# A change to a kernel

A Trainium2 kernel in raw Bass. Each change is traced through the code before it is run; then its result is given, and at the end why.

## The inputs

From the reference program:

~~~python
kernel_name = 'mk_adaln_ffn_d1_seqx_r8_26a2a9'
~~~

The reference program's inputs, by name, type and shape:

~~~text
x: float32 [32, 32, 256]
itok_B_0_7: int32 [32]
L0_cond_Wg: float32 [256, 1024]
L0_cond_Wu: float32 [256, 1024]
L0_cond_Wd: float32 [1024, 256]
L0_cond_Ag: float32 [8, 256, 16]
L0_cond_Bg: float32 [8, 16, 1024]
L0_cond_Au: float32 [8, 256, 16]
L0_cond_Bu: float32 [8, 16, 1024]
L0_cond_Ad: float32 [8, 1024, 16]
L0_cond_Bd: float32 [8, 16, 256]
L0_ffn_ln_w: float32 [256]
L0_ffn_ff_ln_w: float32 [256]
L0_ffn_wq: float32 [256, 2048]
L0_ffn_wk: float32 [256, 512]
L0_ffn_wv: float32 [256, 512]
L0_ffn_wo: float32 [2048, 256]
L0_ffn_wg: float32 [256, 16]
L0_ffn_w1: float32 [16, 256, 256]
L0_ffn_w3: float32 [16, 256, 256]
L0_ffn_w2: float32 [16, 256, 256]
~~~

## The kernel

This version passes the check below. Parts that the changes do not touch are left out, as marked.

~~~python
from contextlib import ExitStack
import numpy as np
import concourse.bass as bass
from concourse import mybir
ALU = mybir.AluOpType
ACT = mybir.ActivationFunctionType
F32 = mybir.dt.float32
F32R = mybir.dt.float32r
BF16 = mybir.dt.bfloat16
I32 = mybir.dt.int32
U32 = mybir.dt.uint32
AX = mybir.AxisListType
P = 128
SEQ = 32
D = 256
KD = D // P
T = 1024
NT = T // P
SPT = P // SEQ
GROUP = 512
NG = T // GROUP
TPG = GROUP // P
# ... lines 23 to 28 left out
HEADS, KVH, HD = 32, 8, 64
QPK = HEADS // KVH
KVP = KVH // 2
HALF = KVH * SPT // 2
QKC = (HEADS + KVH) * HD // GROUP
NE, TOPK = 16, 4
EPS = 1e-5
SCALE = 1.0 / 8.0
WG, WU, BG, BU, WD, AD, MCOLS = 0, 256, 512, 640, 768, 1024, 1152
# ... lines 38 to 49 left out
HXR, XSR, YR, NACC = 4, 8, 6, 3
ROWS_DVE = NT - 2
TOP, INDEX, FLOATS, HIT, SEL, COUNT = 1, 2, 3, 4, 5, 6
W13, W13_LO, WCOLS, W2COLS = 0, KD * 2 * D, KD * 4 * D, KD * D
# ... lines 54 to 56 left out
def build(nc, x, seq_adapter, cond_head, cond_w, qkv_w, wo_w, gate_w, expert_w, norms, consts, ff_row, route_tab, out):
    with ExitStack() as ctx:
        cursor = [nc.sbuf_base + 31 & ~31]
        def sb(name, shape, dt=F32):
            size = mybir.dt.size(dt) * int(np.prod(shape[1:]))
            t = nc.alloc_sbuf_tensor_at(name, shape, dt, offset=cursor[0])
            cursor[0] += size + 31 & ~31
            assert cursor[0] <= nc.sbuf_usable_end, (name, cursor[0], nc.sbuf_usable_end)
            return t
        def pair(name, shape):
            return sb(name + "_hi", shape, F32R), sb(name + "_lo", shape, F32R)
        def sem(name):
            return ctx.enter_context(nc.semaphore(name))
        def ps(name, shape):
            return ctx.enter_context(nc.psum_tensor(name, shape, F32))
        resid = sb("resid", [P, NT, D])
        ident = sb("ident", [P, P])
# ... lines 74 to 84 left out
        rstd1 = sb("rstd1", [P, NT])
# ... lines 86 to 99 left out
        xa_parts = [pair("xa0", [P, 2, GROUP]), None]
        xa = sb("xa", [P, 2, GROUP])
        xT[1] = pair("xT1", [P, KD, GROUP])
        xa_parts[1] = pair("xa1", [P, 2, GROUP])
        da_hi, da_lo = pair("da", [P, GROUP])
        silu_g = sb("silu_g", [P, 2, GROUP])
        act = sb("act", [P, 2, GROUP])
# ... lines 107 to 120 stand in the diff
        top8 = sb("top8", [P, NT, 8])
# ... lines 122 to 129 stand in the diff
        sel = sb("sel", [P, NT, NE], BF16)
# ... lines 131 to 136 stand in the diff
        v_blk = sb("v_blk", [P, 2, KVH, SPT, HD], F32R)
        probs_at = cursor[0]
        pT_hi, pT_lo = pair("pT", [P, KVH, P])
        shared = probs_end = cursor[0]
        cursor[0] = probs_at
        o_rows = sb("o_rows", [P, SPT, KVP, P])
        assert cursor[0] == shared
        qc = sb("qc", [P, 2, GROUP])
        qs = sb("qs", [P, 2, GROUP])
        qr = sb("qr", [P, QKC, GROUP])
        shared = cursor[0]
# ... lines 148 to 159 stand in the diff
        acc_rows = [nc.alloc_sbuf_tensor_at(f"acc_rows{i}", [P, NT, D], F32, offset=qkv_at + 4 * i * NT * D) for i in range(NACC)]
        cursor[0] = qkv_at + 4 * NE * WCOLS
        msilu = sb("msilu", [P, D])
        mact = sb("mact", [P, 2, D])
        mactT = sb("mactT", [P, KD * P])
        cursor[0] = probs_end
        ew2 = sb("ew2", [P, NE, W2COLS])
        xs = nc.alloc_sbuf_tensor_at("xs", [P, XSR, ROW], F32, offset=staging_at)
        assert XSR * ROW <= 2 * MCOLS
        y = sb("y", [P, YR, D])
        xsT_hi, xsT_lo = pair("xsT", [P, 2, KD * P])
        tab = sb("tab", [1, RCOLS])
        ends = sb("ends", [1, NE])
        full = sb("full", [1, NE, CAP - 1])
# ... lines 174 to 186 left out
        ringA = ps("ringA", [P, 2, GROUP])
        ringT = ps("ringT", [P, 2, GROUP])
        wide = ps("wide", [P, 4, GROUP])
# ... lines 190 to 201 left out
        xT_full, xT_hi_done, xT_lo_done = sem("xT_full"), sem("xT_hi_done"), sem("xT_lo_done")
        xa_full, xa_masked = sem("xa_full"), sem("xa_masked")
# ... lines 204 to 210 stand in the diff
        c_full = sem("c_full")
        meansq1_done, shifted1_done, rstd1_done = sem("meansq1_done"), sem("shifted1_done"), sem("rstd1_done")
# ... lines 213 to 217 left out
        qk_full, qk_read, qk_roped = sem("qk_full"), sem("qk_read"), sem("qk_roped")
        kT_zero, blocks_zero, v_spread = sem("kT_zero"), sem("blocks_zero"), sem("v_spread")
# ... lines 220 to 222 left out
        prob_done, zsum_done, zinv_done = sem("prob_done"), sem("zsum_done"), sem("zinv_done")
        pT_full, pT_hi_done, pT_lo_done = sem("pT_full"), sem("pT_hi_done"), sem("pT_lo_done")
        o_full, o_normed = sem("o_full"), sem("o_normed")
        oT_full, oT_hi_done, oT_lo_done = sem("oT_full"), sem("oT_hi_done"), sem("oT_lo_done")
# ... lines 227 to 229 left out
        route_ready, fill_ready, fill_out, ffw_in, tab_in = (sem(n) for n in ("route_ready", "fill_ready", "fill_out", "ffw_in", "tab_in"))
        acc_set, id_set = sem("acc_set"), sem("id_set")
        FILLS, ACC_SETS = 9, NACC + 1
# ... lines 233 to 239 left out
        hx_out = [sem(f"hx_out{i}") for i in range(HXR)]
# ... lines 241 to 269 left out
        def wait(eng, semaphore, value):
            if isinstance(value, int) and value <= 0:
                return
            eng.wait_ge(semaphore, value)
# ... lines 274 to 279 left out
        def attn_bank(t):
            return wide[:, 3, D:2 * D] if isinstance(t, int) and t == 0 else ringT[:, 1, D:2 * D]
# ... lines 282 to 286 left out
        down_bank = [wide[:, i, 0:D] for i in range(2)]
        xs_bank = [wide[:, 2 + i, 0:KD * P] for i in range(2)]
        act_bank = [ringA[:, i, 0:KD * P] for i in range(2)]
        def turned(c, part, qT):
            if c > 0:
                return [(qT[:, c - 1, :, :].rearrange("p s (g q) -> p g s q", g=QPK),
                         ringT[:, c % 2, :].rearrange("p (g s q) -> p g s q", g=QPK, s=SPT))]
            bank = ringT[:, 0, :].rearrange("p (a s k) -> p a s k", a=KVP, s=SPT)
            rows = [slice(j * HD, (j + 1) * HD) for j in range(2)]
            return [(kT_blk[row, :, :, part, j, :], bank[row, :, :, :]) for j, row in enumerate(rows)]
        def o_turned(a, oT):
            return (oT[:, a * QPK:(a + 1) * QPK, :].rearrange("p g (s q) -> p g s q", s=SPT),
                    ringT[:, a % 2, :].rearrange("p (s g q) -> p g s q", s=SPT, g=QPK))
        def lo_part(lo, full, hi):
            return dict(out=lo, in0=full, in1=hi.bitcast(F32), op=ALU.subtract)
        block = ctx.enter_context(nc.Block())
        @block.sync
        def _(sp):
            def raw(n, src, cols):
                wait(sp, lo_done, n - 1)
# ... lines 307 to 396 left out
        def _(pool):
# ... lines 398 to 411 left out
            def split(n):
# ... lines 413 to 416 left out
                pool.tensor_tensor(**lo_part(lo, staging[:, n % 2, 0:hi.shape[-1]], hi)).then_inc(lo_done, 1)
# ... lines 418 to 425 left out
            def row_scales(g):
# ... lines 427 to 430 left out
                pool.tensor_tensor(rstd1[:, cols], shifted1[:, cols],
                                   cst[:, C_EXP:C_EXP + 1].broadcast_to([P, TPG]), ALU.pow).then_inc(rstd1_done, 1)
            pool.wait_ge(powers_set, 2)
            row_scales(0)
# ... lines 435 to 441 stand in the diff
                wait(pool, qkT_full, QKC * t)
                cos = qc[:, c % 2, :].rearrange("p (h f d) -> p h f d", f=2, d=HD // 2)
                sin = qs[:, c % 2, :].rearrange("p (h f d) -> p h f d", f=2, d=HD // 2)
                rot = qr[:, c, :].rearrange("p (h f d) -> p h f d", f=2, d=HD // 2)
                for f in range(2):
                    last = pool.tensor_tensor(rot[:, :, f, :], cos[:, :, f, :], sin[:, :, 1 - f, :], ALU.add)
                last.then_inc(qk_roped, 1)
            def shift(t, half):
                pool.wait_ge(zmax_done, 2 * t + half + 1)
# ... lines 451 to 453 left out
            def moe_rows(t):
                if t == 0:
                    pool.wait_ge(ffw_in, 16)
                if t >= HXR:
                    pool.wait_ge(hx_out[t % HXR], 16 * TOPK * (t // HXR))
# ... lines 459 to 472 left out
            def scatter(m, k):
                if k == 0:
                    pool.wait_ge(slot_done, m + 1)
                    pool.wait_ge(id_set, m + 1)
                    if m < ROWS_DVE:
                        pool.wait_ge(h2_ready, m + 1)
                    else:
                        pool.wait_ge(last_rows, m - ROWS_DVE + 1)
                    pool.wait_ge(gates_done, m + 1)
                    if m == 0:
                        pool.wait_ge(fill_out, 16 * FILLS)
                pool.indirect_dma_start(out=rows_dram, out_offset=bass.IndirectOffsetOnAxis(slot[:, m, k:k + 1], 0),
                                        in_=hx[:, m % HXR, :], in_offset=None, bounds_check=SLOTS + P - 1
                                        ).then_inc(hx_out[m % HXR], 16)
# ... lines 487 to 526 left out
            def gates(m):
                pool.wait_ge(ginv_done, m + 1)
                pool.tensor_tensor(hx[:, m % HXR, WT:WT + NE], picked[:, m, :], ginv[:, m:m + 1].broadcast_to([P, NE]),
                                   ALU.mult).then_inc(gates_done, 1)
            def send(m):
                gates(m)
                for k in range(TOPK):
                    scatter(m, k)
# ... lines 535 to 540 left out
            pool.tensor_tensor(wg_f[:, :, :], staging[:, n % 2, 0:KD * NE].rearrange("p (k n) -> p k n", k=KD),
                               cst[:, C_FF:C_FF + KD].unsqueeze(2).broadcast_to([P, KD, NE]), ALU.mult).then_inc(wg_scaled, 1)
# ... lines 543 to 546 left out
            pool.tensor_tensor(**lo_part(wg_lo[:, :, :], wg_f[:, :, :], wg_hi[:, :, :])).then_inc(lo_done, 1)
            attend(1, moe=False)
            attend(2)
            for t in range(3, NT - 2):
                attend(t)
# ... lines 552 to 561 stand in the diff
            send(t - 2)
            pick(t - 1)
            send(t - 1)
            moe_rows(t)
            pick(t)
            send(t)
            pool.wait_ge(acc_set, 16 * ACC_SETS)
            for b in range(NBLK):
                pool.wait_ge(y_done, b + 1)
                wait(pool, y_out[b % NACC], 16 * (b // NACC))
# ... lines 572 to 576 left out
        def _(act_e):
            def copy(out, in_, scale=None):
                if scale is None:
                    return act_e.activation(out, in_, ACT.Copy)
                return act_e.activation(out, in_, ACT.Copy, scale=scale)
# ... lines 582 to 590 left out
            def hidden(s):
                act_e.wait_ge(pair_full, s + 1)
                wait(act_e, act_done, s - 1)
                act_e.activation(silu_g[:, s % 2, :], gu[s % 2][0], ACT.Silu).then_inc(silu_done, 1)
                act_e.wait_ge(act_done, s + 1)
                wait(act_e, act_used, s - 1)
                copy(act_hi[:, s % 2, :], act[:, s % 2, :]).then_inc(act_hi_done, 1)
            def rows_out(g):
                act_e.wait_ge(c_full, g + 1)
                for i in range(TPG):
                    rows = wide[:, i // 2, (i % 2) * D:(i % 2 + 1) * D]
                    copy(resid[:, g * TPG + i, :], rows)
                    wait(act_e, meansq1_done, g * TPG + i)
                    act_e.activation(xa[:, 1, 0:D], rows, ACT.Square, scale=D ** -0.5,
                                     accum_out=meansq1[:, g * TPG + i:g * TPG + i + 1]).then_inc(meansq1_done, 1)
            def kl_hi(moe, attn):
                if moe is not None:
                    wait(act_e, logit_full, moe)
                    copy(h2T_hi[:, :, :].rearrange("p k n -> p (k n)"), kl_bank(moe)[:, 0:KD * P]).then_inc(h2T_hi_done, 1)
                if attn is not None:
                    for k in range(KD):
                        last = copy(hT_hi[:, k, :], attn_bank(attn)[:, k * P:(k + 1) * P],
                                    cst[:, C_LN + k:C_LN + k + 1])
# ... lines 614 to 620 stand in the diff
                act_e.wait_ge(x1_done, t + 1)
                act_e.wait_ge(meansq1_done, NT) if isinstance(t, int) and t == 0 else wait(act_e, meansq2_done, t)
                act_e.activation(squares[:, :], resid[:, t, :], ACT.Square, scale=D ** -0.5,
                                 accum_out=meansq2[:, t:t + 1]).then_inc(meansq2_done, 1)
            def turned_hi(t, chunks_):
                for c in chunks_:
                    act_e.wait_ge(qkT_full, QKC * t + c + 1)
                    for dst, src in turned(c, 0, qT_hi):
                        last = copy(dst, src)
                    last.then_inc(qkT_hi_done, 1)
            def outputs_hi(t, a):
                act_e.wait_ge(oT_full, KVP * t + a + 1)
                copy(*o_turned(a, oT_hi)).then_inc(oT_hi_done, 1)
            def exponentials(t):
                for half in range(2):
                    act_e.wait_ge(z_shifted, 2 * t + half + 1)
                    zv = z[:, half * 2:half * 2 + 2, :, :].rearrange("p a n k -> p (a n k)")
                    act_e.activation(zv, zv, ACT.Exp).then_inc(prob_done, 1)
            def probs_hi(t, j):
                act_e.wait_ge(pT_full, 2 * t + j + 1)
# ... lines 641 to 646 stand in the diff
            def gate_sum(m):
                act_e.wait_ge(picked_done, m + 1)
                act_e.activation(picked[:, m, :], picked[:, m, :], ACT.Copy, accum_out=gsum[:, m:m + 1]).then_inc(gsum_done, 1)
            def attend(t, before=True, moe=True, rows=True):
                if moe:
                    residual_square(t - 2)
                if before:
                    for a in range(1, KVP):
                        outputs_hi(t - 1, a)
                exponentials(t)
                for j in range(2):
# ... lines 658 to 664 stand in the diff
                if rows or moe:
                    act_e.wait_ge(kl_full, t + 3)
                    kl_hi(t - 2 if moe else None, t + 2 if rows else None)
                outputs_hi(t, 0)
# ... lines 669 to 702 left out
            def expert_hi(i):
                e = ORDER[i]
                act_e.wait_ge(ew_in[load_sem(i)], 32 if i < 4 else 64)
                copy(ew[:, e, W13:W13_LO], ew_raw[e][:, :]).then_inc(ew_hi_done, 1)
# ... lines 707 to 714 left out
            act_e.wait_ge(kl_full, NT + 2)
            kl_hi(t - 2, None)
# ... lines 717 to 739 stand in the diff
                act_e.wait_ge(xsT_full, b + 1)
                wait(act_e, m_full, b - 1)
                copy(xsT_hi[:, b % 2, :], xs_bank[b % 2]).then_inc(xsT_hi_done, 1)
            def silu(b):
                act_e.wait_ge(m_full, b + 1)
                wait(act_e, m_act, b)
                act_e.activation(msilu[:, :], gu_bank[b % 2][:, 0:D], ACT.Silu).then_inc(m_silu, 1)
            def scaled(b):
# ... lines 748 to 755 left out
                copy(y[:, b % YR, :], down_bank[b % 2], g).then_inc(y_done, 1)
            rows_hi(0)
            for b in range(NBLK + 3):
                if b + 1 < NBLK:
                    rows_hi(b + 1)
                if b >= 3:
# ... lines 762 to 769 stand in the diff
        def _(dve):
            def first_split(n):
                _src, hi, lo = chunks[n]
                dve.wait_ge(raw_in[n], 16)
                dve.wait_ge(hi_in[n], 16)
                dve.tensor_tensor(**lo_part(lo, staging[:, n, 0:hi.shape[-1]], hi)).then_inc(lo_done, 1)
# ... lines 776 to 781 stand in the diff
            dve.wait_ge(ids_in, 16)
            dve.wait_ge(mask_step, 1)
# ... lines 784 to 795 left out
            def masked(dst, g, src):
                picked = amask[:, g * TPG * SPT:(g + 1) * TPG * SPT].unsqueeze(2).broadcast_to([P, TPG * SPT, SEQ])
# ... lines 798 to 816 left out
            def kl_lo(moe, attn):
# ... lines 818 to 820 left out
                if attn is not None:
                    for k in range(KD):
                        last = dve.scalar_tensor_tensor(
# ... lines 824 to 827 left out
            def rope_products(t, c):
                dve.wait_ge(qk_full, QKC * t + c + 1)
                wait(dve, qk_roped, QKC * t + c - 1)
                heads = GROUP // HD
                src = ringA[:, c % 2, :].rearrange("p (h d) -> p h d", d=HD)
                for dst, col in ((qc, C_COS), (qs, C_SIN)):
                    table = cst[:, col:col + HD].unsqueeze(1).broadcast_to([P, heads, HD])
                    last = dve.tensor_tensor(dst[:, c % 2, :].rearrange("p (h d) -> p h d", d=HD), src, table, ALU.mult)
                last.then_inc(qk_read, 1)
# ... lines 837 to 839 left out
            def v_low(t):
                dve.wait_ge(v_hi_done, t + 1)
                dve.tensor_tensor(**lo_part(v[:, 1, :], ringA[:, 1, :], v[:, 0, :])).then_inc(v_lo_done, 1)
            def turned_low(t, c):
                dve.wait_ge(qkT_hi_done, QKC * t + c + 1)
                for (hi, src), (lo, _src) in zip(turned(c, 0, qT_hi), turned(c, 1, qT_lo)):
                    last = dve.tensor_tensor(**lo_part(lo, src, hi))
                last.then_inc(qkT_lo_done, 1)
# ... lines 848 to 877 left out
            v_low(0)
            for c in range(3, QKC):
                turned_low(0, c - 3)
                rope_products(0, c)
            for c in range(2, QKC):
                turned_low(0, c)
            rows_low(None, 1)
            def outputs_low(t, a):
                dve.wait_ge(oT_hi_done, KVP * t + a + 1)
                dve.tensor_tensor(**lo_part(o_turned(a, oT_lo)[0], o_turned(a, oT_hi)[1], o_turned(a, oT_hi)[0])
                                  ).then_inc(oT_lo_done, 1)
            def probs_low(t, j):
                dve.wait_ge(pT_hi_done, 2 * t + j + 1)
                half = slice(j * 4, (j + 1) * 4)
                dve.tensor_tensor(**lo_part(pT_lo[:, half, :].rearrange("p a n -> p (a n)"), ringT[:, j, :],
# ... lines 893 to 899 stand in the diff
                for part, more in ((0, mask), (1, zv)):
                    if part:
                        dve.wait_ge(z_masked, 4 * t + (2 * half + 1))
                    src = wide[:, pairs, part * 2 * P:(part + 1) * 2 * P]
                    dve.scalar_tensor_tensor(out=zv, in0=src, scalar=SCALE, in1=more,
                                             op0=ALU.mult, op1=ALU.add).then_inc(z_masked, 1)
                dve.wait_ge(z_masked, 4 * t + (2 * half + 2))
                dve.tensor_reduce(zmax[:, half * HALF:(half + 1) * HALF], z[:, pairs, :, :].rearrange("p a n k -> p (a n) k"),
                                  AX.X, ALU.max).then_inc(zmax_done, 1)
            def sums(t):
                dve.wait_ge(prob_done, 2 * t + 2)
                dve.tensor_reduce(zsum[:, :], z[:, :, :, :].rearrange("p a n k -> p (a n) k"), AX.X, ALU.add).then_inc(zsum_done, 1)
                dve.wait_ge(zsum_done, t + 1)
                dve.reciprocal(zinv[:, :, :, :].rearrange("p a j s -> p (a j s)"), zsum[:, :]).then_inc(zinv_done, 1)
            def norm(t, pairs):
                dve.wait_ge(o_full, t + 1)
                dve.wait_ge(zinv_done, t + 1)
                for a in pairs:
                    inv = zinv[:, a, :, :].unsqueeze(3).broadcast_to([P, 2, SPT, HD])
                    dve.tensor_tensor(o_rows[:, :, a, :].rearrange("p s (j d) -> p j s d", j=2),
                                      wide[:, a, :].rearrange("p (j s d) -> p j s d", j=2, s=SPT), inv, ALU.mult).then_inc(o_normed, 1)
            def last_moe_rows(m):
                if m == ROWS_DVE:
                    dve.wait_ge(ffw_in, 16)
                dve.wait_ge(hx_out[m % HXR], 16 * TOPK * (m // HXR))
                dve.wait_ge(x1_done, m + 1)
                dve.wait_ge(rstd2_done, m + 1)
                dve.scalar_tensor_tensor(out=hx[:, m % HXR, 0:D], in0=resid[:, m, :], scalar=rstd2[:, m:m + 1], in1=ffw[:, :],
                                         op0=ALU.mult, op1=ALU.mult).then_inc(last_rows, 1)
# ... lines 929 to 958 left out
            def gate_scale(m):
                dve.wait_ge(gsum_done, m + 1)
                dve.reciprocal(ginv[:, m:m + 1], gsum[:, m:m + 1]).then_inc(ginv_done, 1)
            def attend(t, before=True, moe=True, rows=True):
# ... lines 963 to 971 left out
                if before:
                    outputs_low(t - 1, 2)
                    outputs_low(t - 1, 3)
                if t >= 4:
                    gate_scale(t - 4)
                rope_products(t + 1, 1)
                probs_low(t, 0)
                probs_low(t, 1)
# ... lines 980 to 992 stand in the diff
                turned_low(t + 1, 4)
                if rows or moe:
                    rows_low(t - 2 if moe else None, t + 2 if rows else None)
                outputs_low(t, 0)
                if before:
# ... lines 998 to 1008 left out
            def expert_lo(i):
                e = ORDER[i]
                dve.wait_ge(ew_hi_done, i + 1)
                dve.tensor_tensor(**lo_part(ew[:, e, W13_LO:WCOLS], ew_raw[e][:, :], ew[:, e, W13:W13_LO])).then_inc(ew_lo_done, 1)
# ... lines 1013 to 1025 stand in the diff
            place(t - 3)
            slots(t - 3)
            sums(t)
            gate_scale(t - 3)
            norm(t, range(KVP))
            read_logits(t - 2)
# ... lines 1032 to 1048 stand in the diff
            slots(t - 1)
# ... lines 1050 to 1063 stand in the diff
            def act_turned(b):
                dve.wait_ge(mT_full, b + 1)
                wait(dve, d_full, b)
                dve.tensor_copy(mactT[:, :], act_bank[b % 2]).then_inc(mT_done, 1)
            def gated(b):
                dve.wait_ge(m_silu, b + 1)
                wait(dve, mT_full, b - 1)
                dve.tensor_tensor(mact[:, b % 2, :], msilu[:, :], gu_bank[b % 2][:, D:2 * D], ALU.mult).then_inc(m_act, 1)
            def block_table():
# ... lines 1073 to 1079 left out
                dve.tensor_tensor(earlier[:, :, :], tab[:, R_TRI:R_BLK].rearrange("o (e f) -> o e f", f=NE),
                                  more[:, :].unsqueeze(1).broadcast_to([1, NE, NE]), ALU.mult).then_inc(tab_step, 1)
# ... lines 1082 to 1085 left out
                dve.tensor_tensor(over[:, :, :], tab[:, R_BLK:R_OFF].unsqueeze(2).broadcast_to([1, NDYN, NE]),
                                  end_blk[:, :].unsqueeze(1).broadcast_to([1, NDYN, NE]), ALU.is_ge).then_inc(tab_step, 1)
# ... lines 1088 to 1094 left out
                dve.tensor_reduce(row_sum[:, :], passed[:, :, :], AX.X, ALU.add).then_inc(tab_step, 1)
                dve.wait_ge(tab_step, 9)
# ... lines 1097 to 1112 stand in the diff
                for h in range(NT // 2):
                    tiles = slice(2 * h, 2 * h + 2)
                    rows = acc_rows[b % NACC][:, tiles, :]
                    dve.wait_ge(acc_in[i * NT // 2 + h], 16)
                    wait(dve, acc_summed, (i - 1) * NT // 2 + h + 1)
                    if b < NBLK - 1:
                        dve.tensor_tensor(resid[:, tiles, :], resid[:, tiles, :], rows, ALU.add).then_inc(acc_summed, 1)
                    else:
                        dve.tensor_tensor(rows, rows, resid[:, tiles, :], ALU.add).then_inc(out_rows, 1)
        @block.tensor
        def _(pe):
            def product(out, st, mv, first, last):
                terms = ((st[0], mv[0]), (st[0], mv[1]), (st[1], mv[0]))
                for i, (a, b) in enumerate(terms):
                    mm = pe.matmul(out, a, b, start=first and i == 0, stop=last and i == 2, skip_group_check=True)
                return mm
            def turn_x(g, k):
# ... lines 1130 to 1132 left out
                for i in range(TPG):
                    mm = pe.transpose(xT_bank(g, k)[:, i * P:(i + 1) * P], x_rows[:, i, k * P:(k + 1) * P], ident[:, :])
                mm.then_inc(xT_full, 1)
            def x_adapters(g, i):
# ... lines 1137 to 1139 left out
                for k in range(KD):
                    pe.wait_ge(xT_lo_done, KD * g + k + 1)
                    c = (AG, AU)[i] + k * P
                    mm = product(xa_bank(g, i), (head_hi[:, c:c + P], head_lo[:, c:c + P]),
                                 (xT[g][0][:, k, :], xT[g][1][:, k, :]), k == 0, k == KD - 1)
                mm.then_inc(xa_full, 1)
            def gate_up(s):
# ... lines 1147 to 1157 left out
                for i, c in enumerate((BG, BU)):
                    pe.wait_ge(xa_lo_done, 2 * g + i + 1)
                    mm = product(gu[m % 2][i], (cw_hi[:, m, c:c + P], cw_lo[:, m, c:c + P]),
                                 (xa_parts[g][0][:, i, :], xa_parts[g][1][:, i, :]), False, True)
                mm.then_inc(pair_full, 1)
            def down(s):
                g, m, h = s // MH, s % MH, s % 2
                pe.wait_ge(act_lo_done, s + 1)
                if m == 0:
                    wait(pe, meansq1_done, TPG * g)
# ... lines 1168 to 1171 left out
                mm = product(wide[:, 2, :], (cw_hi[:, m, AD:AD + P], cw_lo[:, m, AD:AD + P]),
                             (act_hi[:, h, :], act_lo[:, h, :]), m == 0, m == MH - 1)
                mm.then_inc(act_used, 1)
            def down_b(g):
                pe.wait_ge(da_lo_done, g + 1)
                for i in range(TPG):
                    tok = slice(i * P, (i + 1) * P)
                    mm = product(wide[:, i // 2, (i % 2) * D:(i % 2 + 1) * D], (da_hi[:, tok], da_lo[:, tok]),
                                 (head_hi[:, BD:BD + D], head_lo[:, BD:BD + D]), False, i % 2 == 1)
                mm.then_inc(c_full, 1)
            def rows_turned(moe, attn):
                if moe is not None:
                    pe.wait_ge(x1_done, moe + 1)
                    for k in range(KD):
                        mm = pe.transpose(kl_bank(moe)[:, k * P:(k + 1) * P], resid[:, moe, k * P:(k + 1) * P], ident[:, :])
# ... lines 1187 to 1193 stand in the diff
                    pe.wait_ge(lo_done, FIRST_QKV + c + 1)
                if c == 0:
                    pe.wait_ge(hT_lo_done, t + 1)
                    wait(pe, x1_done, t - 2)
                elif c == 1:
                    wait(pe, v_lo_done, t)
                    wait(pe, logit_read, t - 3)
                    wait(pe, placed_done, t - 4)
                elif isinstance(t, int) and t == 0 and c in (3, QKC):
                    pe.wait_ge(*((v_lo_done, 1) if c == 3 else (qk_read, 2)))
                else:
                    pe.wait_ge(qk_read, QKC * t + c - 1)
                for k in range(KD):
                    mm = product(ringA[:, c % 2, :], (hT_hi[:, k, :], hT_lo[:, k, :]),
                                 (qkvw_hi[:, c, k, :], qkvw_lo[:, c, k, :]), k == 0, k == KD - 1)
                mm.then_inc(qk_full if c < QKC else v_full, 1)
            def turn_qk(t, c):
                pe.wait_ge(qk_roped, QKC * t + c + 1)
                if isinstance(t, int) and t == 0 and c == 0:
                    pe.wait_ge(act_done, MH * NG)
# ... lines 1214 to 1217 left out
                for n in range(GROUP // P):
                    mm = pe.transpose(ringT[:, c % 2, n * P:(n + 1) * P], qr[:, c, n * P:(n + 1) * P], ident[:, :])
                mm.then_inc(qkT_full, 1)
            def scores(t, half):
# ... lines 1222 to 1224 left out
                for a in range(2 * half, 2 * half + 2):
                    pe.wait_ge(qkT_lo_done, QKC * t + a + 2)
                    bank = wide[:, a, :].rearrange("p (x s k) -> p x s k", x=4, s=SPT)
                    for s in range(SPT):
                        k_ = kT_blk[:, a, s, :, :, :].rearrange("p x j k -> p (x j k)")
                        for i, qT in enumerate((qT_hi, qT_lo)):
                            mm = pe.matmul(bank[:, :, s, :], qT[:, a, s, :], k_, start=i == 0, stop=i == 1, skip_group_check=True)
                mm.then_inc(s_full, 1)
            def turn_p(t, j, before):
# ... lines 1234 to 1240 left out
                for a in range(KVP):
                    n = j * 4 + a
                    rows = z[:, n // 2, (n % 2) * SPT:(n % 2 + 1) * SPT, :].rearrange("p s k -> p (s k)")
                    mm = pe.transpose(ringT[:, j, a * P:(a + 1) * P], rows, ident[:, :])
                mm.then_inc(pT_full, 1)
            def heads_out(t):
                pe.wait_ge(v_lo_done, t + 1)
                pe.wait_ge(v_spread, 16 * SPT * (t + 1))
                for h in range(KVH):
# ... lines 1250 to 1252 left out
                    mm = product(wide[:, h // 2, (h % 2) * D:(h % 2 + 1) * D], (pT_hi[:, h, :], pT_lo[:, h, :]), v_, True, True)
                mm.then_inc(o_full, 1)
            def turn_o(t, a):
                pe.wait_ge(o_normed, KVP * t + a + 1)
                if a < 2 and isinstance(t, int) and t == NT - 1:
                    pe.wait_ge(*((pT_lo_done, 2 * NT) if a == 0 else (h2T_lo_done, NT - 2)))
                elif a == 0:
                    pe.wait_ge(qkT_lo_done, QKC * (t + 2))
                elif a == 1:
                    if not isinstance(t, int) or t + 2 < NT:
                        pe.wait_ge(hT_lo_done, t + 3)
                    if isinstance(t, int):
                        wait(pe, h2T_lo_done, t - 1)
                else:
                    pe.wait_ge(oT_lo_done, KVP * t + a - 1)
                for s in range(SPT):
                    mm = pe.transpose(ringT[:, a % 2, s * P:(s + 1) * P], o_rows[:, s, a, :], ident[:, :])
                mm.then_inc(oT_full, 1)
            def attention_out(t, part, attn=True):
                if part == 0:
                    pe.wait_ge(oT_lo_done, KVP * (t + 1))
                    if isinstance(t, int) and t == 0:
                        pe.wait_ge(lo_done, FIRST_WO + OCHUNKS)
                    if attn:
                        pe.wait_ge(qk_read, QKC * (t + 3))
                    else:
                        pe.wait_ge(x1_done, t)
                for n in range(2 * part, 2 * part + 2):
                    mm = product(ringA[:, 0, 0:D], (oT_hi[:, n, :], oT_lo[:, n, :]), (wo_hi[:, n, :], wo_lo[:, n, :]),
# ... lines 1282 to 1290 stand in the diff
                gate_up(s)
                if s == MH + 1:
# ... lines 1293 to 1318 left out
            def bank_read(logits_of, ranks_of):
                wait(pe, logit_read, logits_of)
                wait(pe, placed_done, ranks_of)
            def logits(m):
                pe.wait_ge(h2T_lo_done, m + 1)
                pe.wait_ge(v_lo_done, min(m + 4, NT))
                for k in range(KD):
                    mm = product(logit_bank, (h2T_hi[:, k, :], h2T_lo[:, k, :]),
                                 (wg_hi[:, k, :], wg_lo[:, k, :]), k == 0, k == KD - 1)
                mm.then_inc(logit_full, 1)
            def ranks(m):
                if m == 0:
                    pe.wait_ge(route_ready, 4)
                pe.wait_ge(hit_step, COUNT * m + SEL)
# ... lines 1333 to 1338 stand in the diff
                    turn_o(t - 1, 1)
                scores(t, 1)
                project(t + 1, 0)
                if before:
                    turn_o(t - 1, 2)
                    turn_o(t - 1, 3)
# ... lines 1345 to 1350 left out
                if before:
# ... lines 1352 to 1356 left out
                    for c in range(2, QKC):
                        attention_out(t - 1, c - 1)
                        turn_qk(t + 1, c)
                    attention_out(t - 1, QKC - 1)
                    attention_out(t - 1, QKC)
                else:
# ... lines 1363 to 1372 stand in the diff
                if before:
                    attention_out(t - 1, QKC + 1)
                turn_o(t, 0)
                if before:
                    attention_out(t - 1, QKC + 2)
# ... lines 1378 to 1403 left out
            attention_out(t - 1, 2, False)
            attention_out(t - 1, 3, False)
            bank_read(t - 2, t - 2)
# ... lines 1407 to 1416 stand in the diff
                attention_out(t, part, False)
                if part == 0:
                    rows_turned(t - 1, None)
                if part == 3:
# ... lines 1421 to 1431 left out
            pe.matmul(ends_bank, all_ones[:, :], before_[:, NT, :], start=True, stop=True, skip_group_check=True).then_inc(ends_full, 1)
            def rows_in_turned(b):
                pe.wait_ge(xs_in[b % XSR], 16 * (b // XSR + 1))
                wait(pe, xsT_lo_done, b - 1)
                for k in range(KD):
                    mm = pe.transpose(xs_bank[b % 2][:, k * P:(k + 1) * P], xs[:, b % XSR, k * P:(k + 1) * P], ident[:, :])
                mm.then_inc(xsT_full, 1)
            def gate_up_e(b, e):
# ... lines 1440 to 1442 left out
                for k in range(KD):
# ... lines 1444 to 1446 left out
                    mm = product(gu_bank[b % 2], (xsT_hi[:, b % 2, tok], xsT_lo[:, b % 2, tok]), w, k == 0, k == KD - 1)
                mm.then_inc(m_full, 1)
            def act_turn(b):
                pe.wait_ge(m_act, b + 1)
                wait(pe, mT_done, b - 1)
                for k in range(KD):
                    mm = pe.transpose(act_bank[b % 2][:, k * P:(k + 1) * P], mact[:, b % 2, k * P:(k + 1) * P], ident[:, :])
                mm.then_inc(mT_full, 1)
            def down_e(b, e):
                pe.wait_ge(mT_done, b + 1)
                wait(pe, y_done, b - 1)
                for k in range(KD):
                    w = ew2[:, bass.ds(e, 1), k * D:(k + 1) * D].rearrange("p o n -> p (o n)")
                    mm = pe.matmul(down_bank[b % 2], mactT[:, k * P:(k + 1) * P], w, start=k == 0, stop=k == KD - 1)
# ... lines 1461 to 1470 left out
            def keep_clock(n):
                for _ in range(n):
                    pe.matmul(gu_bank[1], ident[:, :], resid[:, 0:2, :].rearrange("p t d -> p (t d)"), start=True, stop=True,
                              skip_group_check=True)
# ... lines 1475 to 1492 left out
def lay_out(inputs):
# ... lines 1494 to 1513 left out
    half = HD // 2
# ... lines 1515 to 1537 left out
~~~

## The check

Each version is built for the chip and then run in the instruction-level simulator with its race detector on. The run must end, and the outputs must be finite and agree with the reference within bounds. A version can fail by a data race, a semaphore race, a deadlock, NaN or inf, wrong values, a read of memory that it has not written, or a refusal by the build. The simulator fills memory that was never written with NaN and refuses most reads of bytes that still belong to an earlier tile.

## Change 1, to the kernel above

~~~diff
--- before.py
+++ after.py
@@ -107,14 +107,14 @@
         act_hi, act_lo = pair("actp", [P, 2, GROUP])
         fill = sb("fill", [P, ROW])
         cursor[0] = overlay
-        hrow = sb("hrow", [P, 2, D])
+        hrow = sb("hrow", [P, 1, D])
+        squares = sb("squares", [P, D])
         hT_hi, hT_lo = pair("hT", [P, KD, P])
         wo_hi, wo_lo = pair("wo", [P, KVP * QPK, D])
         hole = cursor[0]
         h2T_hi, h2T_lo = pair("h2T", [P, KD, P])
         hx = sb("hx", [P, HXR, ROW])
         ffw = sb("ffw", [P, D])
-        squares = sb("squares", [P, D])
         below_diag = sb("below_diag", [P, P], BF16)
         all_ones = sb("all_ones", [P, P], BF16)
         logit = sb("logit", [P, NT, NE])
@@ -122,8 +122,6 @@
         topi = sb("topi", [P, NT, 8], U32)
         topf = sb("topf", [P, NT, TOPK])
         negmax = sb("negmax", [P, NT])
-        ex = sb("ex", [P, NT, NE])
-        picked = sb("picked", [P, NT, NE])
         gsum = sb("gsum", [P, NT])
         ginv = sb("ginv", [P, NT])
         hit = sb("hit", [P, NT, TOPK, NE])
@@ -131,6 +129,7 @@
         before_ = sb("before_", [P, NT + 1, NE], BF16)
         placed = sb("placed", [P, TOPK, NE])
         slot = sb("slot", [P, NT, TOPK], I32)
+        v = sb("v", [P, 2, GROUP], F32R)
         assert cursor[0] <= hole + 4 * KD * T * 2, cursor[0] - hole
         cursor[0] = hole + 4 * KD * T * 2
         kT_blk = sb("kT_blk", [P, KVP, SPT, 2, 2, SEQ], F32R)
@@ -148,12 +147,12 @@
         qT_hi, qT_lo = pair("qT", [P, KVP, SPT, P])
         after = cursor[0]
         z = sb("z", [P, KVP, 2 * SPT, SEQ])
-        cursor[0] = after
-        v = sb("v", [P, 2, GROUP], F32R)
         zmax = sb("zmax", [P, KVH * SPT])
         zsum = sb("zsum", [P, KVH * SPT])
         zinv = sb("zinv", [P, KVP, 2, SPT])
         oT_hi, oT_lo = pair("oT", [P, KVP * QPK, P])
+        ex = sb("ex", [P, NT, NE])
+        picked = sb("picked", [P, NT, NE])
         end_of_attention = cursor[0]
         ew = nc.alloc_sbuf_tensor_at("ew", [P, NE, WCOLS], F32R, offset=qkv_at)
         ew_raw = [nc.alloc_sbuf_tensor_at(f"ew_raw{e}", [P, W13_LO], F32, offset=qkv_at + 4 * (e * WCOLS + W13_LO)) for e in range(NE)]
@@ -204,7 +203,7 @@
         xa_hi_done, xa_lo_done = sem("xa_hi_done"), sem("xa_lo_done")
         da_masked, da_hi_done, da_lo_done = sem("da_masked"), sem("da_hi_done"), sem("da_lo_done")
         silu_done = sem("silu_done")
-        act_done = sem("act_done")
+        act_done, act_zero = sem("act_done"), sem("act_zero")
         act_hi_done = sem("act_hi_done")
         act_lo_done = sem("act_lo_done")
         act_used = sem("act_used")
@@ -435,7 +434,7 @@
             pool.wait_ge(rstd1_done, 1)
             def attention_rows(t):
                 wait(pool, kl_full, t)
-                pool.tensor_tensor(hrow[:, 1, :], resid[:, t, :], rstd1[:, bass.ds(t, 1)].broadcast_to([P, D]),
+                pool.tensor_tensor(hrow[:, 0, :], resid[:, t, :], rstd1[:, bass.ds(t, 1)].broadcast_to([P, D]),
                                    ALU.mult).then_inc(h_ready, 1)
             def rope_add(t, c):
                 pool.wait_ge(qk_read, QKC * t + c + 1)
@@ -552,10 +551,12 @@
             attend(NT - 2, rows=False)
             t = NT - 1
             moe_rows(t - 2)
+            gates(t - 4)
             for half in range(2):
                 shift(t, half)
+                for k in range(2):
+                    scatter(t - 4, 2 * half + k)
             pick(t - 3)
-            send(t - 4)
             send(t - 3)
             pick(t - 2)
             moe_rows(t - 1)
@@ -614,7 +615,6 @@
                     last.then_inc(hT_hi_done, 1)
             def v_part(t):
                 act_e.wait_ge(v_full, t + 1)
-                wait(act_e, zsum_done, t)
                 wait(act_e, v_spread, 16 * SPT * t)
                 copy(v[:, 0, :], ringA[:, 1, :]).then_inc(v_hi_done, 1)
             def residual_square(t):
@@ -641,6 +641,9 @@
                 copy(pT_hi[:, j * 4:(j + 1) * 4, :].rearrange("p a n -> p (a n)"), ringT[:, j, :]).then_inc(pT_hi_done, 1)
             def gates_exp(m):
                 act_e.wait_ge(hit_step, COUNT * m + TOP)
+                if m == 0:
+                    act_e.wait_ge(fill_out, 16 * FILLS)
+                    act_e.wait_ge(acc_set, 16 * ACC_SETS)
                 copy(negmax[:, m:m + 1], top8[:, m, 0:1], -1.0).then_inc(negmax_done, 1)
                 act_e.wait_ge(negmax_done, m + 1)
                 act_e.activation(ex[:, m, :], logit[:, m, :], ACT.Exp, bias=negmax[:, m:m + 1]).then_inc(exp_done, 1)
@@ -658,7 +661,7 @@
                     probs_hi(t, j)
                 if t >= 3:
                     gates_exp(t - 3)
-                first_turned = 1 if before else 3
+                first_turned = 1 if before else 2
                 turned_hi(t + 1, range(first_turned))
                 v_part(t + 1)
                 turned_hi(t + 1, range(first_turned, QKC))
@@ -717,23 +720,24 @@
             gate_sum(t - 3)
             for i in range(2):
                 expert_hi(i)
-            for a in range(KVP):
+            for a in range(2):
                 outputs_hi(t, a)
             gates_exp(t - 2)
+            for a in range(2, KVP):
+                outputs_hi(t, a)
             residual_square(t - 1)
             gate_sum(t - 2)
-            expert_hi(2)
             act_e.wait_ge(kl_full, NT + 3)
             kl_hi(t - 1, None)
+            expert_hi(2)
             gates_exp(t - 1)
-            for i in range(3, 5):
-                expert_hi(i)
             gate_sum(t - 1)
             residual_square(t)
             act_e.wait_ge(kl_full, NT + 4)
             kl_hi(t, None)
             gates_exp(t)
             gate_sum(t)
+            act_e.activation(ex[:, 0, 0:1], ex[:, 0, 0:1], ACT.Silu)
             act_e.wait_ge(ends_full, 1)
             copy(ends[:, :], ends_bank[0:1, :]).then_inc(ends_done, 1)
             def rows_hi(b):
@@ -762,8 +766,8 @@
                     if b - 3 == NE:
                         act_e.wait_ge(tab_done, 2)
                     scaled(b - 3)
-                if b + 5 < NE:
-                    expert_hi(b + 5)
+                if b + 3 < NE:
+                    expert_hi(b + 3)
                 if b < NBLK:
                     silu(b)
         @block.vector
@@ -776,6 +780,7 @@
             def x_low(g, k):
                 dve.wait_ge(xT_hi_done, KD * g + k + 1)
                 dve.tensor_tensor(**lo_part(xT[g][1][:, k, :], xT_bank(g, k), xT[g][0][:, k, :])).then_inc(xT_lo_done, 1)
+            dve.memset(act[:, 0, :], 0.0).then_inc(act_zero, 1)
             x_low(0, 0)
             first_split(0)
             x_low(0, 1)
@@ -893,7 +898,6 @@
                                             pT_hi[:, half, :].rearrange("p a n -> p (a n)"))).then_inc(pT_lo_done, 1)
             def mask_scores(t, half):
                 dve.wait_ge(s_full, 2 * t + half + 1)
-                dve.wait_ge(v_spread, 16 * SPT * (t + 1))
                 pairs = slice(half * 2, half * 2 + 2)
                 mask = cst[:, C_MASK:C_MASK + 2 * P].unsqueeze(1).broadcast_to([P, 2, 2 * P])
                 zv = z[:, pairs, :, :].rearrange("p a n k -> p a (n k)")
@@ -980,13 +984,22 @@
                 rope_products(t + 1, 2)
                 rope_products(t + 1, 3)
                 sums(t)
-                rope_products(t + 1, 4)
-                turned_low(t + 1, 0)
-                norm(t, (0,))
-                turned_low(t + 1, 1)
-                norm(t, (1,))
-                turned_low(t + 1, 2)
-                v_low(t + 1)
+                if before:
+                    rope_products(t + 1, 4)
+                    turned_low(t + 1, 0)
+                    norm(t, (0,))
+                    turned_low(t + 1, 1)
+                    norm(t, (1,))
+                    turned_low(t + 1, 2)
+                    v_low(t + 1)
+                else:
+                    turned_low(t + 1, 0)
+                    rope_products(t + 1, 4)
+                    turned_low(t + 1, 1)
+                    norm(t, (0,))
+                    v_low(t + 1)
+                    turned_low(t + 1, 2)
+                    norm(t, (1,))
                 norm(t, (2,))
                 turned_low(t + 1, 3)
                 norm(t, (3,))
@@ -1013,13 +1026,13 @@
             dve.wait_ge(eidx_f_done, 1)
             t = NT - 1
             slots(t - 4)
+            gate_scale(t - 4)
             hits(t - 3)
             mask_scores(t, 0)
             outputs_low(t - 1, 1)
             mask_scores(t, 1)
             outputs_low(t - 1, 2)
             outputs_low(t - 1, 3)
-            gate_scale(t - 4)
             for j in range(2):
                 probs_low(t, j)
             rows_low(t - 2, None)
@@ -1032,17 +1045,16 @@
             outputs_low(t, 0)
             outputs_low(t, 1)
             hits(t - 2)
+            expert_lo(0)
             outputs_low(t, 2)
+            outputs_low(t, 3)
             residual(t - 1)
-            outputs_low(t, 3)
-            last_moe_rows(t - 1)
             place(t - 2)
             slots(t - 2)
             gate_scale(t - 2)
-            for i in range(2):
-                expert_lo(i)
             rows_low(t - 1, None)
-            expert_lo(2)
+            last_moe_rows(t - 1)
+            expert_lo(1)
             read_logits(t - 1)
             hits(t - 1)
             place(t - 1)
@@ -1050,14 +1062,12 @@
             gate_scale(t - 1)
             residual(t)
             rows_low(t, None)
-            last_moe_rows(t)
             read_logits(t)
             hits(t)
+            last_moe_rows(t)
             place(t)
             slots(t)
             gate_scale(t)
-            for i in range(3, 5):
-                expert_lo(i)
             def rows_lo(b):
                 dve.wait_ge(xsT_hi_done, b + 1)
                 dve.tensor_tensor(**lo_part(xsT_lo[:, b % 2, :], xs_bank[b % 2], xsT_hi[:, b % 2, :])).then_inc(xsT_lo_done, 1)
@@ -1097,16 +1107,16 @@
                 dve.tensor_tensor(row_sum[:, :], row_sum[:, :], tab[:, R_OFF:RCOLS], ALU.add).then_inc(tab_step, 1)
                 dve.wait_ge(tab_step, 10)
                 dve.tensor_scalar(blk_rows[:, :], row_sum[:, :], float(SLOTS), None, ALU.min).then_inc(tab_done, 1)
-            dve.wait_ge(hx_out[t % HXR], 16 * TOPK * NT // HXR)
             block_table()
+            expert_lo(2)
             rows_lo(0)
             for b in range(NBLK + 2):
                 if b + 1 < NBLK:
                     rows_lo(b + 1)
                 if b >= 2:
                     act_turned(b - 2)
-                if b + 5 < NE:
-                    expert_lo(b + 5)
+                if b + 3 < NE:
+                    expert_lo(b + 3)
                 if b < NBLK:
                     gated(b)
             for i, b in enumerate(range(NBLK - NACC, NBLK)):
@@ -1187,7 +1197,7 @@
                 if attn is not None:
                     pe.wait_ge(h_ready, attn + 1)
                     for k in range(KD):
-                        mm = pe.transpose(attn_bank(attn)[:, k * P:(k + 1) * P], hrow[:, 1, k * P:(k + 1) * P], ident[:, :])
+                        mm = pe.transpose(attn_bank(attn)[:, k * P:(k + 1) * P], hrow[:, 0, k * P:(k + 1) * P], ident[:, :])
                 mm.then_inc(kl_full, 1)
             def project(t, c):
                 if isinstance(t, int) and t == 0:
@@ -1282,9 +1292,15 @@
                                  n == 0, n == KVP * QPK - 1)
                 if part == OPARTS - 1:
                     mm.then_inc(y_full, 1)
+            def first_clock(n):
+                for _ in range(n):
+                    pe.matmul(wide[:, 0, :], act[:, 0, 0:P], act[:, 0, :], start=True, stop=True, skip_group_check=True)
+            pe.wait_ge(act_zero, 1)
+            first_clock(1)
             pe.wait_ge(ident_done, 1)
             for k in range(KD):
                 turn_x(0, k)
+            first_clock(1)
             for i in range(2):
                 x_adapters(0, i)
             for s in range(MH * NG):
@@ -1333,6 +1349,10 @@
                 pe.matmul(rank_bank, below_diag[:, :], sel[:, m, :], start=True, stop=False, skip_group_check=True)
                 pe.matmul(rank_bank, all_ones[:, :], before_[:, m, :], start=False, stop=True, skip_group_check=True
                           ).then_inc(rank_full, 1)
+            def unread_products(n):
+                for _ in range(n):
+                    pe.matmul(ringA[:, 0, :], ident[:, :], resid[:, 0:2, :].rearrange("p t d -> p (t d)"), start=True, stop=True,
+                              skip_group_check=True)
             def attend(t, before=True, moe=True, rows=True):
                 scores(t, 0)
                 if before:
@@ -1363,10 +1383,14 @@
                     turn_qk(t + 1, 0)
                     turn_qk(t + 1, 1)
                     project(t + 1, 4)
+                    project(t + 1, QKC)
                     turn_qk(t + 1, 2)
-                    project(t + 1, QKC)
+                    pe.wait_ge(qk_read, QKC * 2)
+                    unread_products(1)
                     turn_qk(t + 1, 3)
+                    unread_products(1)
                     turn_qk(t + 1, 4)
+                    unread_products(1)
                 if rows or moe:
                     pe.wait_ge(qkT_lo_done, QKC * (t + 1) + 4)
                     rows_turned(t - 2 if moe else None, t + 2 if rows else None)
@@ -1407,10 +1431,12 @@
             logits(t - 2)
             turn_o(t, 0)
             turn_o(t, 1)
-            for a in range(2, KVP):
-                attention_out(t - 1, 2 * a, False)
-                attention_out(t - 1, 2 * a + 1, False)
-                turn_o(t, a)
+            attention_out(t - 1, 4, False)
+            attention_out(t - 1, 5, False)
+            turn_o(t, 2)
+            turn_o(t, 3)
+            attention_out(t - 1, 6, False)
+            attention_out(t - 1, 7, False)
             bank_read(t - 1, t - 2)
             ranks(t - 2)
             for part in range(OPARTS):
~~~

### Trace

**Step 1. Hunks in order.**
- `hrow` shrinks to one row. `squares` takes the second row's bytes. `ex` and `picked` leave the hole and `v` enters it.
- `v` no longer shares bytes with `z`. `ex` and `picked` follow `oT`.
- New semaphore `act_zero`. `hrow[:, 0, :]` replaces index 1.
- Pool tail: `gates(3)` precedes the shifts, and tile 3's scatters go between them.
- ACT: `v_part` loses its `zsum_done` wait; `gates_exp(0)` gains two waits; `first_turned` is 2; the tail is reordered, with a dummy Silu; expert lookahead drops from 5 to 3.
- DVE: memset of `act`; `mask_scores` loses its `v_spread` wait; tile 0 order changes; tail reordered; one `hx_out` wait is dropped.
- PE: `first_clock` into `wide[:, 0]`, `unread_products` into `ringA[:, 0]`, `project(1,5)` earlier, tail reordered.

**Step 2. Does the hole still fit?** Limit 4·2·1024·2 = 16384 bytes. The `h2T` pair is 2048. `hx` is 16·ROW; ROW is not printed, but `XSR * ROW <= 2 * MCOLS` gives ROW ≤ 288. If a row is D + NE + one id = 273, `hx` is 4368, padded to 4384. Then `ffw` 1024, two BF16 squares 512, `logit` 512, `top8` 256, `topi` 256, `topf` 128, `negmax`, `gsum` and `ginv` 96, `hit` 2048, `sel` 256, `before_` 288, `placed` 256, `slot` 128, `v` 4096. The total is 16288, so 96 bytes remain. ROW up to 280 fits; 288 would not. The deciding constant is left out.

**Step 3. Bytes shared with experts.** `ew` spans 16·2048·4 = 131072 bytes from `qkv_at`; `msilu`, `mact` and `mactT` add 4096. The qkv weights are 49152 bytes. If the overlay starts right behind them, `probs_end` lies at 49152 + 86016 = 135168, which matches exactly. Expert 6 then begins at `hrow`, and its first 4096 bytes are `hrow`, `squares` and `hT`. Could a weight DMA land on `squares` while `residual_square(7)` writes it? `ew_raw` starts at the second 4096 bytes. The first half is written by `copy(ew[:, e, W13:W13_LO], ...)` on ACT, and with only experts 0 to 2 of ORDER converted before the loop, the others follow `residual_square(7)` and ACT's later wait for `negmax_done` 8.

**Step 4. `slot` and `v`.** `slot` moves from hole offset about 14112 to 12064, inside expert 11's raw half (8192 to 12288), a DMA target. The load must follow tile 7's scatter reads. Sync's waits are left out, so this stays unconfirmed. `v`'s last spread is far earlier than those loads. What phase one kept under `v` is also unprinted.

**Step 5. Removed waits on `z` and `v`.** `z` and `v` no longer overlap. `v_part` retains `v_spread, 16 * SPT * t`, guarding both halves because `v_low` waits `v_hi_done`. `mask_scores(t)` overwrites `z` after `s_full`, which PE reaches after `turn_p(t-1)`. `heads_out` has its own `v_spread` wait. These removals close.

**Step 6. `ex` and `picked`.** They sit about 141696 bytes past the overlay. `ew2` ends at 118784, `y` at 124928, `xsT` at 129024; the small tables appear to end well short. The new ACT waits suggest that `fill` was there. `acc_set` is issued in unseen code; if it depended on ACT past `attend(3)` it would hang, but a source in the old fill bytes points to early issue. Pool writes `picked` after ACT's exponent. The dummy Silu writes `ex[:, 0, 0:1]` after `picked_done` ordered pool's read, and the element is initialised.

**Step 7. First clock.** DVE fills `act[:, 0, :]`, PE waits `act_zero`, and both operands are F32 with a 512-column output, one bank. DVE's later write of `act` follows `pair_full`, which follows the second clock product. `wide` banks 0 and 1 are accumulated by `down` later. If `xT_bank(0, k)` were `wide[:, 0]`, the second product would destroy an unread transpose; that definition is left out.

**Step 8. Tile 0 by hand.** QKC = 5. `project(1,4)` waits `qk_read` 8 and `project(1,5)` waits 9, satisfied by `rope_products(1,3)`. `turned_low(1,0)` needs `turn_qk(1,0)`, already issued, and ACT's `qkT_hi_done` behind it. PE then waits `qk_read` 10, given by `rope_products(1,4)`, which depends on nothing beyond `project(1,4)`. Only then does the unread product overwrite `ringA` bank 0; `v` reads bank 1. ACT turns chunks 0 and 1, runs `v_part(1)`, then turns 2. DVE does `v_low(1)` before `turned_low(1,2)`, matching that order. `norm(0,(0,))` already preceded `turned_low(1,1)` previously, so `heads_out` cannot sit behind `turn_qk(1,3)`. No cycle. `resid[:, 0:2]` changes next in `residual(0)`, after later PE work.

**Step 9. Pool tail, t = 7.** `gates(3)` needs `ginv_done` 4. DVE's `gate_scale(3)` now precedes `mask_scores(7, 0)`. It needs `gate_sum(3)`; ACT's tail sums tile t-3, so tile 3 most likely belongs to `attend(6)`. `slots(3)` comes first on DVE. Scatter indices run 0,1 then 2,3, so `hx_out[3]` still receives 64.

**Step 10. Remaining tail.** DVE `hits(5)` precedes `outputs_low(7,2)`; ACT's `gates_exp(5)` precedes `outputs_hi(7,2)`, so the order agrees. `turn_o(7,2)` waits `oT_lo_done` 29 and `turn_o(7,3)` waits 30, from outputs 0 and 1. `attention_out(6,7)` then frees `residual(6)`. `last_moe_rows(6)` needs pool's `moe_rows(6)`, behind `pick(5)`, whose hits and exponent are complete. `last_moe_rows(7)` follows `hits(7)` and needs `moe_rows(7)`, behind `send(6)`, whose `gate_scale(6)` is earlier. No cycle appears.

**Step 11. Experts and the dropped wait.** ACT and DVE convert 0, 1, 2 and then b + 3, so every index through 15 occurs once on each. `gated(b)` needs expert b, converted by iteration b − 3. The removed `hx_out` wait protected no printed write of `block_table`; `rows_lo(0)` still follows the gather of scattered rows.

**Step 12. Weighing.** No printed line yields a failure. The riskiest new access is ACT and DMA reuse around `squares` and `slot`; the first closes through the raw half starting at `W13_LO`, the second rests on unseen load waits. The hole's size, `xT_bank` and the `acc_set` issue point are lesser unknowns. The forecast is a pass, with a data race as the main alternative.

Verdict before the run: it passes the check (chance of passing: 71 in 100).

### Result

The version failed with a data race.

~~~text
RaceCondition: Single-core race (core 0)
WRITE(oT_hi_132) without proper synchronization with prior op READ(oT_hi_132) which is PE instruction #2085, but this WRITE is only synchronized with PE instructions through #2083.
Prior Instruction I-7066 :  PE Matmult out=[dt.float32@ringA_set:[[1024, 128], [1, 256]]] in=[dt.float32r@wo_lo_98_set+3072:[[4096, 128], [1, 256]], dt.float32r@oT_hi_132_set+1536:[[2048, 128], [1, 128]]] start_tensor_calc=False stop_tensor_calc=False tile_size=(128, 128) tile_position=(0, 0) 
Current Instruction I-2132 : ACT Activation wait:S[oT_full]>=32 out=[dt.float32r@oT_hi_132_set+1536:[[2048, 128], [1, 512]]] in=[dt.float32@ringT_set+512:[[1024, 128], [32, 4], [128, 4], [1, 32]], 0, 1, 0] func=ActivationFunctionType.Copy  update:S[oT_hi_done]++1
~~~

## Trying a fix

ACT's write is `outputs_hi(7, 3)`: a = 3 starts at 3·4·128 = 1536, and `oT_full` 32 comes from `turn_o(7, 3)`. The PE read, #2085, is in `attention_out(6, 6)`: `wo_lo` offset 3072 is 12·256, and `oT_hi` offset 1536 is 12·128, so n = 12. The change issues `turn_o(t, 3)` before parts 6 and 7 of tile 6. Its last transpose, likely #2083, releases ACT to overwrite heads 12 to 15 while those parts have yet to read them; DVE's `outputs_low(7, 3)` then endangers `oT_lo` likewise. `oT_full` 32 must follow both parts. Moving only `turn_o(t, 3)` behind them supplies that without a semaphore. `turn_o(t, 2)` already follows parts 4 and 5, the readers of heads 8 to 11, and can stay.

~~~diff
--- before.py
+++ after.py
@@ -1435,7 +1435,7 @@
             attention_out(t - 1, 5, False)
             turn_o(t, 2)
-            turn_o(t, 3)
             attention_out(t - 1, 6, False)
             attention_out(t - 1, 7, False)
+            turn_o(t, 3)
             bank_read(t - 1, t - 2)
             ranks(t - 2)
~~~

The count 32 of `oT_full` now follows every read of tile 6's heads 12 to 15, so both halves of `oT` are safe. Parts 6 and 7 have no wait of their own, and `turn_o(7, 3)` needs `oT_lo_done` 30 from `outputs_low(7, 1)`, so no cycle arises. No space or count changes. The remaining risk is a later race in the expert loads or in the left-out waits on bytes around `slot` and `hx`. Chance of passing: 84 in 100.

The patched version passed the check.

In the passing version PE's issue order together with ACT's wait for `oT_full` orders these accesses. The patched version was not run on a chip. The patch cures the fault but takes back this part of the change: the tail's turns and products again stand as before it, only written out, so `turn_o(t, 3)` is no longer issued ahead of parts 6 and 7; the other parts of the change stay. "`oT_full` 32 must follow both parts" is too strong: an ACT wait for `y_full` 7 before the write would also do.

## Why change 1 failed

The deciding rule is from the Trainium skill's architecture page: engines run independently and only semaphores order them. A count raised by a PE instruction says nothing of PE instructions issued after it. Before the change, in-order issue on PE put every read of tile 6's last four heads ahead of the transposes that release ACT. No other wait protected those bytes from ACT, and `oT` has no tile index. A chip could be harmed, because ACT may replace tile 6's heads before PE reads them (not run).

The trace in hindsight. Step 10 went wrong. It recorded that `turn_o(7,3)` waits 30 and said "`attention_out(6,7)` then frees `residual(6)`", asking only whether the new order could deadlock. It never asked what `outputs_hi(7, 3)` overwrites. Step 8 is false where it says that `rope_products(1,4)` "depends on nothing beyond `project(1,4)`": it also waits for `qk_roped` 8, which Pool raises. That played no part in this failure.

The printed code showed it. `copy(*o_turned(a, oT_hi))` writes `oT[:, a * QPK:(a + 1) * QPK, :]`, and `for n in range(2 * part, 2 * part + 2)` gives the heads that each part reads. Setting the two ranges side by side for a = 3 and parts 6 and 7, next to ACT's one wait, `act_e.wait_ge(oT_full, KVP * t + a + 1)`, would have found the overlap.

Step 12 therefore falsely said that no printed line yields a failure, and it ranked `squares` and `slot` as riskiest. The hole total of step 2, 16288 under its assumed row, and the waits 29 and 30 recount correctly.

To carry over. When a producer is moved ahead of reads on the same in-order queue, check whether its semaphore lets another engine overwrite what those reads still need; the old issue order may have been the only guard on a buffer reused from tile to tile.
